# Startup of the two-layer GNN kernel: weight load order, per-block transposes of Wv feeding the Wv·Wo product, and the interleaving with the adjacency transposes

A Trainium2 kernel in Tile, reviewed for correctness before it was run.

## The reference

~~~python
import numpy as np
import jax
import jax.numpy as jnp
def _softmax(x, axis=-1):
    return jax.nn.softmax(x, axis=axis)
def _gelu(x):
    return jax.nn.gelu(x, approximate=True)
def _silu(x):
    return jax.nn.silu(x)
def _sigmoid(x):
    return jax.nn.sigmoid(x)
def _layernorm(x, axis=-1, eps=1e-5):
    m = jnp.mean(x, axis=axis, keepdims=True)
    v = jnp.var(x, axis=axis, keepdims=True)
    return (x - m) / jnp.sqrt(v + eps)
def _scatter_add(tgt, idx, src, axis=0):
    return tgt.at[idx].add(src)
def _segment_sum(src, seg, n):
    return jax.ops.segment_sum(src, seg, n)
kernel_name = 'mk_adj_preln_d2_adj_512_86c548'
def setup_inputs(seed: int = 0):
    np.random.seed(seed)
    _w = jnp.asarray
    def _rec_inputs():
        import jax
        import jax.numpy as jnp
        _gk = jax.random.key(seed)
        x = -0.0003929 + 0.9999 * jax.random.normal(jax.random.fold_in(_gk, 1), (32, 512, 512), jnp.float32)
        _w = (1.0 + jnp.arange(512, dtype=jnp.float32)) ** -0.5
        _w = _w / _w.mean()
        _pij = jnp.clip(0.0078125 * _w[:, None] * _w[None, :], 0.0, 1.0)
        _a = jax.random.uniform(jax.random.fold_in(_gk, 2), (512, 512)) < _pij
        _a = jnp.logical_or(_a, jnp.eye(512, dtype=bool))
        _af = _a.astype(jnp.float32)
        _af = _af * jax.random.uniform(jax.random.fold_in(_gk, 3), (512, 512), jnp.float32, 0.05, 1)
        adj = _af
        return x, adj
    x, adj = _rec_inputs()
    def _L0_gnn_setup():
        import jax, jax.numpy as jnp
        import numpy as np
        B, N, D, O = (8, 4096, 512, 512)
        key = jax.random.key(seed)
        k1, k2, k3, k4 = jax.random.split(key, 4)
        x = jax.random.normal(k1, (B, N, D), dtype=jnp.float32)
        adj = jax.random.uniform(k2, (N, N), dtype=jnp.float32)
        weight = jax.random.normal(k3, (D, O), dtype=jnp.float32) * 0.02
        bias = jax.random.normal(k4, (O,), dtype=jnp.float32) * 0.02
        return {'x': x, 'adj': adj, 'weight': weight, 'bias': bias}
    _L0_gnn_all = _L0_gnn_setup()
    _L0_gnn_in = {k: v for k, v in _L0_gnn_all.items() if k in ('weight', 'bias', )}
    del _L0_gnn_all
    def _L1_gnn_setup():
        import jax, jax.numpy as jnp
        import numpy as np
        B, N, D, H = (4, 2048, 512, 8)
        HD = D // H
        key = jax.random.key(seed)
        ks = jax.random.split(key, 10)
        x = jax.random.normal(ks[0], (B, N, D), dtype=jnp.float32)
        adj = (jax.random.uniform(ks[1], (N, N)) < 0.1).astype(jnp.float32)
        s = 1.0 / np.sqrt(D)
        Wq = jax.random.normal(ks[2], (D, D), dtype=jnp.float32) * s
        Wk = jax.random.normal(ks[3], (D, D), dtype=jnp.float32) * s
        Wv = jax.random.normal(ks[4], (D, D), dtype=jnp.float32) * s
        Wo = jax.random.normal(ks[5], (D, D), dtype=jnp.float32) * s
        bq = jnp.zeros((D,), jnp.float32)
        bk = jnp.zeros((D,), jnp.float32)
        bv = jnp.zeros((D,), jnp.float32)
        bo = jnp.zeros((D,), jnp.float32)
        return {'x': x, 'adj': adj, 'Wq': Wq, 'bq': bq, 'Wk': Wk, 'bk': bk, 'Wv': Wv, 'bv': bv, 'Wo': Wo, 'bo': bo}
    _L1_gnn_all = _L1_gnn_setup()
    _L1_gnn_in = {k: v for k, v in _L1_gnn_all.items() if k in ('Wq', 'bq', 'Wk', 'bk', 'Wv', 'bv', 'Wo', 'bo', )}
    del _L1_gnn_all
    return {
        "x": x,
        "adj": adj,
        "L0_gnn_weight": _L0_gnn_in["weight"],
        "L0_gnn_bias": _L0_gnn_in["bias"],
        "L1_gnn_Wq": _L1_gnn_in["Wq"],
        "L1_gnn_bq": _L1_gnn_in["bq"],
        "L1_gnn_Wk": _L1_gnn_in["Wk"],
        "L1_gnn_bk": _L1_gnn_in["bk"],
        "L1_gnn_Wv": _L1_gnn_in["Wv"],
        "L1_gnn_bv": _L1_gnn_in["bv"],
        "L1_gnn_Wo": _L1_gnn_in["Wo"],
        "L1_gnn_bo": _L1_gnn_in["bo"],
    }
def reference(x, adj, L0_gnn_weight, L0_gnn_bias, L1_gnn_Wq, L1_gnn_bq, L1_gnn_Wk, L1_gnn_bk, L1_gnn_Wv, L1_gnn_bv, L1_gnn_Wo, L1_gnn_bo):
    import jax
    import jax.numpy as jnp
    def _L0_gnn_ref(x, adj, weight, bias):
        import jax, jax.numpy as jnp
        import numpy as np
        B, N, D, O = (8, 4096, 512, 512)
        y = jnp.einsum('nm,bmd->bnd', adj, x)
        out = jnp.einsum('bnd,do->bno', y, weight) + bias
        return out
    def _L1_gnn_ref(x, adj, Wq, bq, Wk, bk, Wv, bv, Wo, bo):
        import jax, jax.numpy as jnp
        import numpy as np
        B, N, D, H = (4, 2048, 512, 8)
        HD = D // H
        b, n, d = x.shape
        q = (x @ Wq + bq).reshape(b, n, H, HD)
        k = (x @ Wk + bk).reshape(b, n, H, HD)
        v = (x @ Wv + bv).reshape(b, n, H, HD)
        scores = jnp.einsum('bqhd,bkhd->bhqk', q, k) / jnp.sqrt(jnp.float32(HD))
        scores = scores + (1.0 - adj)[None, None, :, :] * -1000000000.0
        attn = jax.nn.softmax(scores, axis=-1)
        out = jnp.einsum('bhqk,bkhd->bqhd', attn, v).reshape(b, n, d)
        return out @ Wo + bo
    h = jnp.maximum(_layernorm(x, axis=-1), 0.0)
    x = x + _L0_gnn_ref(h, adj, L0_gnn_weight, L0_gnn_bias)
    h = jnp.maximum(_layernorm(x, axis=-1), 0.0)
    x = x + _L1_gnn_ref(h, adj, L1_gnn_Wq, L1_gnn_bq, L1_gnn_Wk, L1_gnn_bk, L1_gnn_Wv, L1_gnn_bv, L1_gnn_Wo, L1_gnn_bo)
    return x
~~~

## The kernel before

This version passed the check below.

~~~python
from contextlib import ExitStack
import concourse.bass as bass
import concourse.tile as tile
from concourse import mybir
from concourse.masks import make_identity
from concourse._compat import with_exitstack
F32 = mybir.dt.float32
I32 = mybir.dt.int32
U32 = mybir.dt.uint32
AF = mybir.ActivationFunctionType
ALU = mybir.AluOpType
AX = mybir.AxisListType
PSUM = bass.MemoryType.PSUM
DRAM = bass.MemoryType.DRAM
P = 128
HD = 64
EPS = 1e-5
NEG = 1e9
ROOM = 336, 384
@with_exitstack
def gnn_two_layers(ctx: ExitStack, tc: tile.TileContext, x, adj, w0, b0, wq, bq, wk, bk, wv, bv, wo, bo, out):
    nc = tc.nc
    B, N, D = x.shape
    C = N // P
    DC = D // P
    keep = ctx.enter_context(tc.tile_pool(name="keep", bufs=1))
    def big(name):
        return keep.tile([P, C, N], F32, name=name)
    xs, hs = [big(f"x{i}") for i in range(5)], [big(f"h0_{i}") for i in range(2)]
    adjT, yT, w0_s, sel, wvo = big("adjT"), big("yT"), big("w0_s"), big("sel"), big("wvo")
    adjT_s, w0_t = (keep.tile([P, 4, 2, N // 2], F32, name=n) for n in ("adjT_s", "w0_t"))
    wv_s, wo_s = xs[3], xs[4]
    cvo = keep.tile([P, D], F32, name="cvo")
    cvo_c = keep.tile([P, DC], F32, name="cvo_c")
    b0_r = keep.tile([P, D], F32, name="b0_r")
    used = keep.tile([P, C], F32, name="used")
    before = keep.tile([P, C + 1], F32, name="before")
    idx = keep.tile([P, C, 8], U32, name="idx")
    flag = keep.tile([1, 1], I32, name="flag")
    ident = keep.tile([P, P], F32, name="ident")
    ones = keep.tile([P, P], F32, name="ones")
    mhalf = keep.tile([P, C], F32, name="mhalf")
    kept = dict(xs=xs, hs=hs, adjT=adjT, yT=yT, w0_s=w0_s, sel=sel, wv_s=wv_s, wo_s=wo_s, wvo=wvo, adjT_s=adjT_s, w0_t=w0_t,
                cvo=cvo, cvo_c=cvo_c, b0_r=b0_r, used=used, before=before, idx=idx, ident=ident, ones=ones, mhalf=mhalf)
    with ExitStack() as tmp, tc.manual_schedule():
        look = tmp.enter_context(tc.tile_pool(name="look", bufs=1))
        small = tmp.enter_context(tc.tile_pool(name="small0", bufs=4))
        ps_l = tmp.enter_context(tc.tile_pool(name="ps_l", bufs=1, space=PSUM))
        adj_s, mask = (look.tile([P, C, N], F32, name=n) for n in ("adj_s", "mask"))
        part = look.tile([P, D], F32, name="part")
        wt = [look.tile([P, DC, D], F32, name=f"wt{i}") for i in range(2)]
        bt = [look.tile([P, DC], F32, name=f"bt{i}") for i in range(2)]
        bv_c = look.tile([P, DC], F32, name="bv_c")
        wvT = yT
        def rows(w, c, n):
            return w.rearrange("(c p) o -> p c o", p=P)[:, c:c + n, :]
        for t, w in ((wv_s, wv), (wo_s, wo)):
            for c in range(DC):
                (nc.sync, nc.scalar)[c % 2].dma_start(t[:, c:c + 1, :], rows(w, c, 1))
        for t, w in ((adj_s, adj), (xs[0], x[0])):
            for c in (0, 2):
                nc.sync.dma_start(t[:, c:c + 2, :], rows(w, c, 2))
        for t, w in [(wt[0], wq), (wt[1], wk), (w0_s, w0)] + [(xs[1], x[1])] * (B > 1):
            nc.sync.dma_start(t, rows(w, 0, C))
        make_identity(nc, ident)
        nc.gpsimd.memset(ones, 1.0)
        nc.gpsimd.memset(mhalf, -0.5)
        for t, v in ((bv_c, bv), (bt[0], bq), (bt[1], bk)):
            nc.gpsimd.dma_start(t, v.rearrange("(c p) -> p c", p=P))
        first = look.tile([P, 1], F32, name="first")
        nc.scalar.activation(first, ones[:, 0:1], AF.Relu)
        def transposed(t, dst, engines):
            pts = [ps_l.tile([P, C, P], F32, name=f"pt{m}") for m in range(C)]
            for c in range(C):
                for m in range(C):
                    nc.tensor.transpose(pts[m][:, c, :], t[:, c, m * P:(m + 1) * P], ident)
                if c % 2 == 1:
                    yield
            for m in range(C):
                engines[m](dst[:, m, :], pts[m].rearrange("p c q -> p (c q)"))
            yield
        norms = [Norm(nc, small, mhalf, xs[0], hs[0], [0, 1]), Norm(nc, small, mhalf, xs[0], hs[0], [2, 3])]
        top = look.tile([P, C, 8], F32, name="top")
        def peaks(c):
            nc.vector.max(top[:, c, :], mask[:, c, :])
            nc.vector.tensor_scalar(sel[:, c, :], mask[:, c, :], top[:, c, 0:1], None, op0=ALU.is_equal)
        for _ in transposed(wv_s, wvT, (nc.scalar.copy, nc.vector.tensor_copy, nc.scalar.copy, nc.vector.tensor_copy)):
            pass
        for c in range(C):
            nc.scalar.activation(mask[:, c, :], adj_s[:, c, :], AF.Copy, bias=-1.0)
            nc.scalar.activation(mask[:, c, :], mask[:, c, :], AF.Copy, scale=NEG)
        for j in range(DC):
            if j == 0:
                nc.vector.tensor_scalar_mul(part, wo_s[:, 0, :], bv_c[:, 0:1])
            else:
                nc.vector.scalar_tensor_tensor(part, wo_s[:, j, :], bv_c[:, j:j + 1], part, op0=ALU.mult, op1=ALU.add)
        flips = transposed(adj_s, adjT, (nc.scalar.copy,) * 4)
        for i in range(DC):
            ps = ps_l.tile([P, D], F32, name="mm", bufs=2)
            for j in range(DC):
                nc.tensor.matmul(ps, wvT[:, j, i * P:(i + 1) * P], wo_s[:, j, :], start=(j == 0), stop=(j == DC - 1))
            if i == 0:
                next(flips)
                peaks(0)
                peaks(1)
            if i == 1:
                next(flips)
                for n in (0, 1):
                    norms[0].stats(n)
                norms[0].power()
                for v, r in ((b0, b0_r), (bo, cvo)):
                    nc.gpsimd.dma_start(r, bass.AP(tensor=v.tensor, offset=v.offset, ap=[[0, P], [1, D]]))
                norms[1].stats(0)
                norms[0].offset()
                norms[1].stats(1)
                norms[1].power()
            nc.scalar.copy(wvo[:, i, :].rearrange("p (c q e) -> p q c e", q=4, c=4),
                           ps.rearrange("p (q c e) -> p q c e", q=4, c=4))
            if i == 1:
                next(flips)
                norms[0].relu(0)
                norms[0].relu(1)
                peaks(2)
                norms[1].offset()
                peaks(3)
            if i == 2:
                norms[1].relu(0)
                norms[1].relu(1)
        both = look.tile([P, N], F32, name="both")
        nc.vector.tensor_add(both, sel[:, 0, :], sel[:, 1, :])
        for c in range(2, C):
            nc.vector.tensor_add(both, both, sel[:, c, :])
        gap = look.tile([P, C], F32, name="gap")
        nc.vector.tensor_sub(gap, top[:, :, 0], top[:, :, 1])
        least = look.tile([P, 1], F32, name="least")
        nc.vector.tensor_reduce(least, gap, AX.X, ALU.min)
        for i in range(4):
            sum_b(nc, adjT_s, adjT, i)
        sums = look.tile([P, 4], F32, name="sums")
        few = ps_l.tile([P, 4, C], F32, name="few")
        many = ps_l.tile([P, 4, C], F32, name="many")
        count, need, sure = (look.tile([P, 1], F32, name=n) for n in ("count", "need", "sure"))
        def squares(i):
            nc.scalar.activation(bt[i], bt[i], AF.Square, accum_out=sums[:, 2 * i + 1:2 * i + 2])
            nc.scalar.activation(wt[i], wt[i], AF.Square, accum_out=sums[:, 2 * i:2 * i + 1])
        def decide():
            nc.vector.tensor_reduce(count, many[:, 0, :], AX.X, ALU.add)
            fits = look.tile([P, 1], F32, name="fits")
            nc.vector.tensor_scalar(fits, count, float(ROOM[0]), None, op0=ALU.is_le)
            nc.vector.tensor_scalar(count, count, float(ROOM[1]), fits, op0=ALU.is_le, op1=ALU.add)
            nc.vector.tensor_reduce(need, many[:, 1, :], AX.X, ALU.add)
            nc.vector.tensor_scalar(need, need, 130.0, 1000.0, op0=ALU.mult, op1=ALU.add)
            nc.vector.tensor_tensor(sure, least, need, ALU.is_gt)
            nc.vector.tensor_mul(sure, sure, count)
        for d in range(DC):
            ps = ps_l.tile([P, N], F32, name="mm", bufs=2)
            for m in range(C):
                if d == 2 and m == 1:
                    nc.tensor.matmul(many[:, 0, :], ones, used, start=True, stop=True)
                    nc.tensor.matmul(many[:, 1, :], ones, sums, start=True, stop=True)
                if d == 3 and m == 2:
                    nc.tensor.matmul(few[0:1, 1, 0:1], sure, ones[:, 0:1], start=True, stop=True)
                if d == 3 and m == 0:
                    bias = ps_l.tile([P, D], F32, name="pt0")
                    nc.tensor.matmul(bias, ones, part, start=True, stop=True)
                nc.tensor.matmul(ps, hs[0][:, m, d * P:(d + 1) * P], adjT[:, m, :], start=(m == 0), stop=(m == C - 1))
            if d == 0:
                squares(0)
            nc.scalar.copy(yT[:, d, :], ps)
            if d == 0:
                squares(1)
                for m in range(C):
                    nc.tensor.matmul(few[:, 0, m:m + 1], both[:, m * P:(m + 1) * P], ones[:, 0:1], start=True, stop=True)
                if B > 1:
                    norms.append(Norm(nc, small, mhalf, xs[1], hs[1], range(C)))
                    norms[2].stats(0)
                nc.vector.tensor_scalar_min(used, few[:, 0, :], 1.0)
                if B > 1:
                    for c in range(1, C):
                        norms[2].stats(c)
                    norms[2].power()
                for i in range(2):
                    sum_b(nc, w0_t, w0_s, i)
                if B > 1:
                    norms[2].offset()
            if d == 2:
                decide()
                nc.vector.memset(before[:, 0:1], 0.0)
                for m in range(1, C + 1):
                    nc.vector.tensor_add(before[:, m:m + 1], before[:, m - 1:m], many[:, 0, m - 1:m])
                for c in (0, 1):
                    nc.vector.max_index(idx[:, c, :], top[:, c, :], mask[:, c, :])
        nc.vector.tensor_copy(flag, few[0:1, 1, 0:1])
        for c in (2, 3):
            nc.vector.max_index(idx[:, c, :], top[:, c, :], mask[:, c, :])
        nc.vector.tensor_add(cvo, bias, cvo)
        nc.vector.tensor_mul(part.rearrange("p (c q e) -> p c q e", q=4, c=4),
                             cvo.rearrange("p (q c e) -> p c q e", q=4, c=4),
                             ident.rearrange("p (q e) -> p q e", q=4).unsqueeze(1).broadcast_to([P, 4, 4, 32]))
        nc.vector.tensor_reduce(cvo_c, part.rearrange("p (c n) -> p c n", c=DC), AX.X, ALU.add)
        if B > 1:
            for c in range(C):
                norms[2].relu(c)
        for c in range(C):
            nc.vector.tensor_add(xs[0][:, c, :], xs[0][:, c, :], b0_r)
    single = nc.values_load(flag[0:1, 0:1])
    with tc.If(single > 2 * P - 1) as cmp:
        single_path(tc, x, wv, bv, wo, bo, out, kept, ROOM[0])
    with cmp.Else():
        with tc.If(single > P - 1) as cmp2:
            single_path(tc, x, wv, bv, wo, bo, out, kept, ROOM[1])
        with cmp2.Else():
            general_path(tc, x, adj, wq, bq, wk, bk, wv, bv, wo, bo, out, kept)
def blk(t, chunks, cols, half=256):
    return t[:, 2 * chunks:2 * chunks + 2, cols * half:(cols + 1) * half]
def sum_b(nc, s, t, i, half=256):
    b11, b12, b21, b22 = blk(t, 0, 0, half), blk(t, 0, 1, half), blk(t, 1, 0, half), blk(t, 1, 1, half)
    if i == 0:
        nc.vector.tensor_sub(s[:, 0], b12, b11)
    elif i == 1:
        nc.vector.tensor_sub(s[:, 1], b22, s[:, 0])
    elif i == 2:
        nc.vector.tensor_sub(s[:, 2], b22, b12)
    else:
        nc.vector.tensor_sub(s[:, 3], b21, s[:, 1])
class Norm:
    def __init__(self, nc, small, mhalf, src, dst, chunks):
        self.nc, self.small, self.mhalf = nc, small, mhalf
        self.src, self.dst, self.chunks = src, dst, chunks
        n = len(chunks)
        self.mv = small.tile([P, n, nc.vector.BN_AGGR_DIM], F32, name="mv")
        self.rstd = small.tile([P, n], F32, name="rstd")
        self.off = small.tile([P, n], F32, name="off")
    def stats(self, i):
        st = self.small.tile([P, self.nc.vector.BN_STATS_DIM], F32, name="st")
        self.nc.vector.bn_stats(st, self.src[:, self.chunks[i], :])
        self.nc.vector.bn_aggr(self.mv[:, i, :], st)
    def power(self):
        n = len(self.chunks)
        ve = self.small.tile([P, n], F32, name="ve")
        self.nc.vector.tensor_scalar_add(ve, self.mv[:, :, 1], EPS)
        self.nc.gpsimd.tensor_tensor(self.rstd, ve, self.mhalf[:, 0:n], ALU.pow)
    def offset(self):
        self.nc.vector.scalar_tensor_tensor(self.off, self.mv[:, :, 0], -1.0, self.rstd, op0=ALU.mult, op1=ALU.mult)
    def relu(self, i, blocks=False):
        c = self.chunks[i]
        dst, src = self.dst[:, c, :], self.src[:, c, :]
        if blocks:
            dst = dst.rearrange("p (q c e) -> p c q e", q=4, c=4)
            src = src.rearrange("p (c q e) -> p c q e", q=4, c=4)
        self.nc.scalar.activation(dst, src, AF.Relu,
                                  bias=self.off[:, i:i + 1], scale=self.rstd[:, i:i + 1])
@with_exitstack
def single_path(ctx: ExitStack, tc: tile.TileContext, x, wv, bv, wo, bo, out, kept, room):
    nc = tc.nc
    B, N, D = x.shape
    C, DC = N // P, D // P
    HALF, WIDE = N // 2, room // 2
    S = (room + 31) // 32
    xs, hs, adjT, yT, w0_s, sel, wvo, adjT_s, w0_t, cvo, cvo_c, b0_r, used, before, idx, ident, ones, mhalf = (
        kept[k] for k in ("xs", "hs", "adjT", "yT", "w0_s", "sel", "wvo", "adjT_s", "w0_t", "cvo", "cvo_c", "b0_r", "used",
                          "before", "idx", "ident", "ones", "mhalf"))
    consts = ctx.enter_context(tc.tile_pool(name="consts", bufs=1))
    work = ctx.enter_context(tc.tile_pool(name="work", bufs=1))
    small = ctx.enter_context(tc.tile_pool(name="small", bufs=4))
    ps_m = ctx.enter_context(tc.tile_pool(name="ps_m", bufs=6, space=PSUM))
    ps_t = ctx.enter_context(tc.tile_pool(name="ps_t", bufs=2, space=PSUM))
    dram = ctx.enter_context(tc.tile_pool(name="dram", bufs=3, space=DRAM))
    X, H0 = {0: xs[0], 1: xs[1]}, {0: hs[0], 1: hs[1]}
    PUT, H0S, H1, HS, HC, HT, HTS, Z, ZT, ZR = {}, {}, {}, {}, {}, {}, {}, {}, {}, {}
    def load_x(b):
        X[b] = xs[b % 5]
        for c in range(C):
            nc.sync.dma_start(X[b][:, c, :], x[b, c * P:(c + 1) * P, :])
    def sum_a(s, t, i):
        a11, a12, a21, a22 = blk(t, 0, 0), blk(t, 1, 0), blk(t, 0, 1), blk(t, 1, 1)
        if i == 0:
            nc.vector.tensor_add(s[:, 0], a21, a22)
        elif i == 1:
            nc.vector.tensor_sub(s[:, 1], s[:, 0], a11)
        elif i == 2:
            nc.vector.tensor_sub(s[:, 2], a11, a21)
        else:
            nc.vector.tensor_sub(s[:, 3], a12, s[:, 1])
    def product(a, sa, bt, sb, take, half=HALF):
        def gemm(bank, lhs, rhs, first):
            for m in range(2):
                for k in range(2):
                    nc.tensor.matmul(bank[:, m, 0:half], lhs[:, k, m * P:(m + 1) * P], rhs[:, k, :],
                                     start=(first and m == 0 and k == 0), stop=(k == 1), skip_group_check=True)
        u, v, w = None, None, None
        for piece in ("p1", "p5", "u2", "c11", "c22", "c12", "c21"):
            if piece == "p1":
                u = bank = ps_m.tile([P, 2, HALF], F32, name="mm")
                gemm(u, blk(a, 0, 0), blk(bt, 0, 0, half), True)
            elif piece == "p5":
                v = bank = ps_m.tile([P, 2, HALF], F32, name="mm")
                gemm(v, sa[:, 0], sb[:, 0], True)
            elif piece == "u2":
                bank = u
                gemm(u, sa[:, 1], sb[:, 1], False)
            elif piece == "c11":
                w = bank = ps_m.tile([P, 2, HALF], F32, name="mm")
                gemm(w, blk(a, 1, 0), blk(bt, 1, 0, half), True)
            elif piece == "c22":
                bank = u
                gemm(u, sa[:, 2], sb[:, 2], False)
            elif piece == "c12":
                bank = v
                gemm(v, sa[:, 3], blk(bt, 1, 1, half), False)
            else:
                bank = u
                gemm(u, blk(a, 1, 1), sb[:, 3], False)
            meanwhile = yield
            for f in meanwhile or ():
                f()
            take(piece, bank[:, :, 0:half])
    PLACE = {"p1": (0, 0), "p5": (1, 1), "u2": (0, 1), "c11": (0, 0), "c22": (1, 1), "c12": (0, 1), "c21": (1, 0)}
    def take_new(t):
        def take(piece, bank):
            dst = blk(t, *PLACE[piece])
            if piece in ("c11", "c22", "c12"):
                nc.vector.tensor_add(dst, bank, dst)
            else:
                nc.scalar.copy(dst, bank)
        return take
    def take_z(t):
        def take(piece, bank):
            i, k = PLACE[piece]
            dst = blk(t, i, k, WIDE)
            if piece in ("c11", "c22", "c12"):
                nc.vector.tensor_add(dst, bank, dst)
            else:
                for m in range(2):
                    nc.scalar.activation(dst[:, m, :], bank[:, m, :], AF.Identity,
                                         bias=cvo_c[:, 2 * i + m:2 * i + m + 1])
        return take
    def take_onto(t):
        def take(piece, bank):
            dst = blk(t, *PLACE[piece])
            nc.vector.tensor_add(dst, bank, dst)
        return take
    wvo_t = consts.tile([P, 4, 2, HALF], F32, name="wvo_t")
    dest = consts.tile([P, C], I32, name="dest")
    place = consts.tile([P, C], I32, name="place")
    pos = consts.tile([P, C], F32, name="pos")
    yTs = sel.rearrange("p c (a n) -> p c a n", a=2)
    num = ctx.enter_context(tc.tile_pool(name="num", bufs=1))
    upper = num.tile([P, P], F32, name="upper")
    other = num.tile([P, C], F32, name="other")
    gap = num.tile([P, 1], F32, name="gap")
    def number_rows():
        counts = ps_t.tile([P, DC, P], F32, name="pt")
        nc.tensor.matmul(counts[:, 1, 0:C], upper, used, start=True, stop=True)
        nc.tensor.matmul(counts[:, 2, 0:1], upper, ones[:, 0:1], start=True, stop=True)
        nc.vector.tensor_add(pos, counts[:, 1, 0:C], before[:, 0:C])
        for m in range(C):
            nc.vector.tensor_scalar(other[:, m:m + 1], counts[:, 2, 0:1], float(m * P), before[:, C:C + 1],
                                    op0=ALU.add, op1=ALU.add)
        nc.vector.tensor_sub(other, other, pos)
        nc.vector.tensor_sub(pos, pos, other)
        nc.vector.tensor_mul(pos, pos, used)
        nc.vector.tensor_add(pos, pos, other)
        nc.vector.tensor_copy(dest, pos)
    def places():
        table = dram.tile([N, 1], I32, name="table", bufs=1)
        nc.sync.dma_start(table.rearrange("(c p) o -> p (c o)", p=P), dest)
        return table
    def look_up(table):
        for c in range(C):
            nc.gpsimd.indirect_dma_start(
                out=place[:, c:c + 1], out_offset=None, in_=table,
                in_offset=bass.IndirectOffsetOnAxis(ap=idx[:, c, 0:1], axis=0))
    def norm(src, dst, chunks):
        return Norm(nc, small, mhalf, src, dst, chunks)
    def ln0(b):
        H0[b] = hs[b % 2]
        return norm(X[b], H0[b], range(C))
    def add_b0(b, c):
        nc.vector.tensor_add(X[b][:, c, :], X[b][:, c, :], b0_r)
    def h0_sum(b, i):
        if i == 0:
            H0S[b] = work.tile([P, 4, 2, HALF], F32, name="h0s")
        sum_a(H0S[b], H0[b], i)
    def yT_sum(b, i):
        sum_a(yTs, yT, i)
    def aggregate(b):
        return product(H0[b], H0S[b], adjT, adjT_s, take_new(yT))
    def layer0(b):
        return product(yT, yTs, w0_s, w0_t, take_onto(X[b]))
    def layer0_rows(b):
        for c in range(C):
            bank = ps_m.tile([P, D], F32, name="mm")
            for d in range(DC):
                nc.tensor.matmul(bank, yT[:, d, c * P:(c + 1) * P], w0_s[:, d, :], start=(d == 0), stop=(d == DC - 1))
            for f in (yield) or ():
                f()
            nc.vector.tensor_add(X[b][:, c, :], bank, X[b][:, c, :])
    def put_h(b, c):
        if c == 0:
            HS[b] = dram.tile([N, D], F32, name="hs")
        if b == B - 1:
            nc.sync.dma_start(HS[b].rearrange("(c p) d -> p c d", p=P)[:, c:c + 2, :], H1[b][:, c:c + 2, :])
            return
        for i in range(c, c + 2):
            stored = nc.gpsimd.indirect_dma_start(
                out=HS[b], out_offset=bass.IndirectOffsetOnAxis(ap=dest[:, i:i + 1], axis=0),
                in_=H1[b][:, i, :], in_offset=None)
            nc.gpsimd.memset(gap, 0.0)
            for other_rows in PUT.setdefault(b, []):
                tc.declare_no_dep(stored.ins, other_rows.ins, reason="other rows")
            PUT[b].append(stored)
    def get_h(b):
        HC[b] = work.tile([P, S, P], F32, name="hc")
        rows = HS[b].rearrange("(s j) (q f) -> q j s f", j=32, q=4)
        for q in range(4):
            load = nc.sync.dma_start(HC[b][32 * q:32 * q + 32, :, :], rows[q][:, 0:S, :])
            for stored in PUT[b]:
                tc.add_manual_dep(load.ins, stored.ins.name, mybir.DependencyInfo(
                    mybir.DependencyClass.Sync, mybir.DependencyReason.DATA), reason="all rows")
    def get_all(b):
        for c in range(C):
            nc.gpsimd.indirect_dma_start(
                out=hs[0][:, c, :], out_offset=None, in_=HS[b],
                in_offset=bass.IndirectOffsetOnAxis(ap=idx[:, c, 0:1], axis=0))
    def transpose_all(r):
        pt = ps_t.tile([P, DC, P], F32, name="pt")
        for d in range(DC):
            nc.tensor.transpose(pt[:, d, :], hs[0][:, r, d * P:(d + 1) * P], ident)
        nc.scalar.copy(hs[1][:, :, r * P:(r + 1) * P], pt)
    def add_cvo(b, c):
        nc.vector.tensor_add(X[b][:, c, :], X[b][:, c, :], cvo)
    def layer1_rows(b):
        for r in range(C):
            bank = ps_m.tile([P, D], F32, name="mm")
            for d in range(DC):
                if d == 2 and r + 1 < C:
                    transpose_all(r + 1)
                nc.tensor.matmul(bank, hs[1][:, d, r * P:(r + 1) * P], wvo[:, d, :], start=(d == 0), stop=(d == DC - 1))
            x_r = X[b][:, r, :].rearrange("p (q c e) -> p q c e", q=4, c=4)
            nc.vector.tensor_add(x_r, bank.rearrange("p (c q e) -> p q c e", q=4, c=4), x_r)
            nc.sync.dma_start(out[b, r * P:(r + 1) * P, :], X[b][:, r, :])
            for i in range(2):
                add_z(B - 3 + r // 2, 2 * (r % 2) + i, nc.sync if r < 2 else nc.scalar)
    def transpose_h(b, r):
        if r == 0:
            HT[b] = adjT[:, :, 0:32 * S] if b == B - 2 else work.tile([P, DC, 32 * S], F32, name="hT")
        s0, s1 = 4 * r, min(4 * r + 4, S)
        nc.vector.transpose(HT[b][:, :, 32 * s0:32 * s1].rearrange("p c (s j) -> p s c j", j=32),
                            HC[b][:, s0:s1, :].rearrange("p s (c e) -> p s c e", c=4))
    def hT_sum(b, i):
        if i == 0:
            HTS[b] = adjT_s[:, :, :, 0:WIDE] if b == B - 2 else work.tile([P, 4, 2, WIDE], F32, name="hTs")
        sum_b(nc, HTS[b], HT[b], i, WIDE)
    def layer1(b):
        ZT[b] = work.tile([P, DC, 32 * S], F32, name="h0s" if b == B - 2 else "zs")
        if room < 32 * S:
            nc.gpsimd.memset(ZT[b][:, :, room:32 * S], 0.0)
        return product(wvo, wvo_t, HT[b], HTS[b], take_z(ZT[b]), WIDE)
    def put_z(b, s0, s1):
        if b not in Z:
            Z[b] = dram.tile([32 * S, D], F32, name="z")
            ZR[b] = work.tile([P, S, P], F32, name="hc" if b == B - 2 else "zr")
        nc.vector.transpose(ZR[b][:, s0:s1, :].rearrange("p s (c e) -> p s c e", c=4),
                            ZT[b][:, :, 32 * s0:32 * s1].rearrange("p c (s j) -> p s c j", j=32))
        rows = Z[b].rearrange("(s j) (q f) -> q j s f", j=32, q=4)
        for q in range(4):
            eng = nc.scalar if q > 1 and (b, s0) in ((B - 3, 6), (B - 2, 0)) else nc.sync
            eng.dma_start(rows[q][:, s0:s1, :], ZR[b][32 * q:32 * q + 32, s0:s1, :])
    def finish(b):
        for c in range(C):
            nc.gpsimd.indirect_dma_start(
                out=X[b][:, c, :], out_offset=None, in_=Z[b],
                in_offset=bass.IndirectOffsetOnAxis(ap=place[:, c:c + 1], axis=0), compute_op=ALU.add)
    late_z = {B - 3: sel, B - 2: yT}
    def fetch(b):
        for c in range(C):
            nc.gpsimd.indirect_dma_start(
                out=late_z[b][:, c, :], out_offset=None, in_=Z[b],
                in_offset=bass.IndirectOffsetOnAxis(ap=place[:, c:c + 1], axis=0))
    def add_z(b, c, eng):
        nc.vector.tensor_add(X[b][:, c, :], late_z[b][:, c, :], X[b][:, c, :])
        eng.dma_start(out[b, c * P:(c + 1) * P, :], X[b][:, c, :])
    def store(b):
        for c in range(C):
            nc.sync.dma_start(out[b, c * P:(c + 1) * P, :], X[b][:, c, :])
    def run(steps, work_by_step):
        if steps is None:
            for todo in work_by_step:
                for f in todo:
                    f()
            return
        next(steps)
        for todo in work_by_step:
            try:
                steps.send(todo)
            except StopIteration:
                return
    with tc.manual_schedule():
        nc.gpsimd.affine_select(out=upper, in_=ones, compare_op=ALU.is_ge, fill=0.0, base=-1,
                                pattern=[[1, P]], channel_multiplier=-1)
        for b in range(B + 1):
            todo = [[] for _ in range(21)]
            def put(batch, step, f, *args):
                if 0 <= batch < B:
                    todo[step].append(lambda: f(batch, *args))
            put(b - 2, 15 if b == B - 1 else 1, fetch if b > B - 2 else finish)
            if b < 2:
                put(b + 2, 2 * b, load_x)
            if b > 0:
                put(b + 3, 15, load_x)
            for i, step in enumerate((0, 1, 2, 3) if b != 1 else (1, 2, 3, 4)):
                put(b + 1, step, h0_sum, i)
            put(b - 2, 14 if b == B - 1 else 0, put_z, 0, 6)
            if b == B - 1:
                put(b - 2, 13, put_z, 6, S)
            for r, step in enumerate((10, 11, 12) if b in (1, B - 1) else (5, 7, 8) if b < B else ()):
                put(b - 1, step, transpose_h, r)
            for c, step in enumerate((1, 3, 9, 12) if b == 0 else (9, 10, 11, 12) if b == B - 2 else (14, 15, 17, 19)):
                put(b + 1, step, add_b0, c)
            if b < B:
                H1[b] = work.tile([P, C, D], F32, name="h1")
                halves = [norm(X[b], H1[b], [0, 1]), norm(X[b], H1[b], [2, 3])]
            put(b, 6 if b > 0 else 2, lambda b: halves[0].stats(0))
            put(b, 6 if b > 0 else 2, lambda b: halves[0].stats(1))
            put(b, 6 if b > 0 else 2, lambda b: halves[0].power())
            put(b, 7 if b > 0 else 3, lambda b: halves[1].stats(0))
            put(b, 7 if b > 0 else 3, lambda b: halves[0].offset())
            put(b, 8 if b > 0 else 7, lambda b: halves[0].relu(0, b < B - 1))
            put(b, 8 if b > 0 else 7, lambda b: halves[1].stats(1))
            put(b, 8 if b > 0 else 7, lambda b: halves[1].power())
            put(b, 9 if b > 0 else 7, lambda b: halves[0].relu(1, b < B - 1))
            put(b, 9, put_h, 0)
            put(b, 9 if b > 0 else 8, lambda b: halves[1].offset())
            put(b, 10 if b > 0 else 9, lambda b: halves[1].relu(0, b < B - 1))
            put(b, 10, lambda b: halves[1].relu(1, b < B - 1))
            put(b, 11, put_h, 2)
            if b < B - 1:
                put(b - 2, 12, store)
            if b < B - 1:
                put(b, 16, get_h)
            else:
                put(b, 13, get_all)
                for c in range(C):
                    put(b, 15 + c, add_cvo, c)
            for i, step in enumerate((12, 13, 13, 14) if b in (1, B - 1) else (11, 11, 12, 12) if b < B else ()):
                put(b - 1, step, hT_sum, i)
            for i, step in enumerate((13, 13, 13, 14) if b in (0, B - 2) else (14, 15, 16, 18)):
                put(b + 1, step, yT_sum, i)
            if b < B and b != B - 2:
                put(b - 1, 20, put_z, 6, S)
            ahead = []
            put(b + 2, 8, lambda b: ahead.append(ln0(b)))
            for c, step in enumerate((9, 10, 13, 13) if b > 0 else (8, 9, 10, 11)):
                put(b + 2, step, lambda b, c: ahead[0].stats(c), c)
            put(b + 2, 14 if b > 0 else 11, lambda b: ahead[0].power())
            put(b + 2, 17 if b > 0 else 12, lambda b: ahead[0].offset())
            for c, step in enumerate((17, 18, 19, 20) if b > 0 else (12, 13, 14, 14)):
                put(b + 2, step, lambda b, c: ahead[0].relu(c), c)
            if b == 0:
                put(0, 1, lambda b: number_rows())
                for i in (2, 3):
                    put(0, 12, lambda b, i: sum_b(nc, w0_t, w0_s, i), i)
                todo[3] += todo[4] + todo[5] + todo[6]
                run(layer0_rows(0), todo[0:4])
            if b == B - 1:
                put(b, 18, lambda b: transpose_all(0))
            if b == 1:
                tables = []
                put(1, 0, lambda b: tables.append(places()))
                put(1, 16, lambda b: look_up(tables[0]))
                for i, step in enumerate((5, 5, 6, 6)):
                    put(1, step, lambda b, i: sum_a(wvo_t, wvo, i), i)
            if 0 < b < B:
                run(layer0(b), todo[0:7])
            elif b == B:
                run(None, todo[0:7])
            run(aggregate(b + 1) if b + 1 < B else layer1(b - 2) if b < B else None, todo[7:14])
            run(layer1(b - 1) if 0 < b < B and b != B - 2 else None, todo[14:21])
        layer1_rows(B - 1)
@with_exitstack
def general_path(ctx: ExitStack, tc: tile.TileContext, x, adj, wq, bq, wk, bk, wv, bv, wo, bo, out, kept):
    nc = tc.nc
    B, N, D = x.shape
    H = D // HD
    C = N // P
    DC = D // P
    assert N == 512 and D == 512 and DC == H // 2
    xs, hs, adjT, yT, w0_s, mask, wv_s, wo_s, h1s, b0_r, ident = (
        kept[k] for k in ("xs", "hs", "adjT", "yT", "w0_s", "sel", "wv_s", "wo_s", "wvo", "b0_r", "ident"))
    consts = ctx.enter_context(tc.tile_pool(name="consts", bufs=1))
    work = ctx.enter_context(tc.tile_pool(name="work", bufs=2))
    small = ctx.enter_context(tc.tile_pool(name="small", bufs=5))
    ps_s = ctx.enter_context(tc.tile_pool(name="ps_s", bufs=4, space=PSUM))
    ps_t = ctx.enter_context(tc.tile_pool(name="ps_t", bufs=2, space=PSUM))
    ps_m = ctx.enter_context(tc.tile_pool(name="ps_m", bufs=2, space=PSUM))
    X = {}
    def load_x(b):
        X[b] = xs[b % 3]
        for c in range(C):
            nc.sync.dma_start(X[b][:, c, :], x[b, c * P:(c + 1) * P, :])
    def load_w(w, name):
        t = kept[name].rearrange("p a b n -> p a (b n)")
        nc.sync.dma_start(t, w.rearrange("(c p) o -> p c o", p=P))
        return t
    def load_row(v, name):
        t = consts.tile([P, D], F32, name=name)
        nc.gpsimd.dma_start(t, bass.AP(tensor=v.tensor, offset=v.offset, ap=[[0, P], [1, D]]))
        return t
    def load_col(v, name):
        t = consts.tile([P, DC], F32, name=name)
        nc.gpsimd.dma_start(t, v.rearrange("(c p) -> p c", p=P))
        return t
    load_x(0)
    nc.scalar.dma_start(mask, adj.rearrange("(c p) m -> p c m", p=P))
    wq_s, bq_c = load_w(wq, "adjT_s"), load_col(bq, "bq_c")
    wk_s, bk_c = load_w(wk, "w0_t"), load_col(bk, "bk_c")
    bv_r, bo_r = load_row(bv, "bv_r"), load_row(bo, "bo_r")
    mhalf = consts.tile([P, 1], F32, name="mhalf")
    nc.gpsimd.memset(mhalf, -0.5)
    for c in range(C):
        nc.vector.tensor_scalar(mask[:, c, :], mask[:, c, :], 1.0, NEG, op0=ALU.subtract, op1=ALU.mult)
    def norm_relu(src, dst):
        st = small.tile([P, nc.vector.BN_STATS_DIM], F32, name="st")
        nc.vector.bn_stats(st, src)
        mv = small.tile([P, nc.vector.BN_AGGR_DIM], F32, name="mv")
        nc.vector.bn_aggr(mv, st)
        ve = small.tile([P, 1], F32, name="ve")
        nc.vector.tensor_scalar_add(ve, mv[:, 1:2], EPS)
        rstd = small.tile([P, 1], F32, name="rstd")
        nc.gpsimd.tensor_tensor(rstd, ve, mhalf, ALU.pow)
        nc.vector.tensor_scalar(dst, src, mv[:, 0:1], 0.0, op0=ALU.subtract, op1=ALU.max)
        nc.scalar.activation(dst, dst, AF.Copy, scale=rstd)
    H0, YT, H1, H1T, Q, K, V, OT = {}, {}, {}, {}, {}, {}, {}, {}
    def ln0(b, c):
        if c == 0:
            H0[b] = hs[0]
        norm_relu(X[b][:, c, :], H0[b][:, c, :])
        nc.gpsimd.tensor_add(X[b][:, c, :], X[b][:, c, :], b0_r)
    def aggregate(b, d):
        if d == 0:
            YT[b] = hs[1]
        ps = ps_m.tile([P, N], F32, name="mm")
        for m in range(C):
            nc.tensor.matmul(ps, H0[b][:, m, d * P:(d + 1) * P], adjT[:, m, :], start=(m == 0), stop=(m == C - 1))
        nc.scalar.copy(YT[b][:, d, :], ps)
    def layer0(b, c):
        ps = ps_m.tile([P, D], F32, name="mm")
        for d in range(DC):
            nc.tensor.matmul(ps, YT[b][:, d, c * P:(c + 1) * P], w0_s[:, d, :], start=(d == 0), stop=(d == DC - 1))
        nc.vector.tensor_add(X[b][:, c, :], ps, X[b][:, c, :])
        H1[b, c] = h1s[:, c, :]
        norm_relu(X[b][:, c, :], H1[b, c])
        nc.gpsimd.tensor_add(X[b][:, c, :], X[b][:, c, :], bo_r)
    def transpose_h(b, c):
        if c == 0:
            H1T[b] = hs[1]
        pt = ps_t.tile([P, DC, P], F32, name="pt")
        for d in range(DC):
            nc.tensor.transpose(pt[:, d, :], H1[b, c][:, d * P:(d + 1) * P], ident)
        nc.vector.tensor_copy(H1T[b][:, :, c * P:(c + 1) * P], pt)
    def query(b, o):
        if o == 0:
            Q[b] = work.tile([P, DC, N], F32, name="q")
        ps = ps_m.tile([P, N], F32, name="mm")
        for d in range(DC):
            nc.tensor.matmul(ps, wq_s[:, d, o * P:(o + 1) * P], H1T[b][:, d, :], start=(d == 0), stop=(d == DC - 1))
        nc.vector.tensor_scalar(Q[b][:, o, :], ps, bq_c[:, o:o + 1], HD ** -0.5, op0=ALU.add, op1=ALU.mult)
    def key(b, o):
        if o == 0:
            K[b] = work.tile([P, DC, N], F32, name="k")
        ps = ps_m.tile([P, N], F32, name="mm")
        for d in range(DC):
            nc.tensor.matmul(ps, wk_s[:, d, o * P:(o + 1) * P], H1T[b][:, d, :], start=(d == 0), stop=(d == DC - 1))
        nc.scalar.activation(K[b][:, o, :], ps, AF.Identity, bias=bk_c[:, o:o + 1])
    def value(b, c):
        if c == 0:
            V[b] = work.tile([P, C, D], F32, name="v")
        ps = ps_m.tile([P, D], F32, name="mm")
        for d in range(DC):
            nc.tensor.matmul(ps, H1T[b][:, d, c * P:(c + 1) * P], wv_s[:, d, :], start=(d == 0), stop=(d == DC - 1))
        nc.vector.tensor_add(V[b][:, c, :], ps, bv_r)
    E, PT = {}, {}
    STEPS = C * H // 4
    TILES = [(0, 0), (0, 1), (1, 0), (1, 1)]
    def where(g):
        b, r = divmod(g, STEPS)
        p, r = divmod(r, C // 2)
        return b, p, 2 * r
    def scores(g):
        b, p, c0 = where(g)
        tiles = []
        for dc, s in TILES:
            c, rows = c0 + dc, slice(s * HD, (s + 1) * HD)
            ps = ps_s.tile([P, N], F32, name="s")
            nc.tensor.matmul(ps, Q[b][rows, p, c * P:(c + 1) * P], K[b][rows, p, :], start=True, stop=True)
            tiles.append(ps)
        for (dc, s), ps in zip(TILES, tiles):
            e = work.tile([P, N], F32, name="e", bufs=7)
            nc.vector.tensor_add(e, ps, mask[:, c0 + dc, :])
            nmax = small.tile([P, 1], F32, name="nmax")
            nc.vector.tensor_reduce(nmax, e, AX.X, ALU.max, negate=True)
            rs = small.tile([P, 1], F32, name="rs")
            nc.scalar.activation(e, e, AF.Exp, bias=nmax, accum_out=rs)
            ri = small.tile([P, 1], F32, name="ri")
            nc.vector.reciprocal(ri, rs)
            nc.vector.tensor_scalar_mul(e, e, ri)
            E[g, dc, s] = e
    def transpose_p(g, dc, s):
        b, p, c0 = where(g)
        c = c0 + dc
        if c == 0:
            PT[b, p, s] = work.tile([P, C, N], F32, name="pT", bufs=2)
        e = E.pop((g, dc, s))
        pt = ps_t.tile([P, C, P], F32, name="pt")
        for k in range(C):
            nc.tensor.transpose(pt[:, k, :], e[:, k * P:(k + 1) * P], ident)
        nc.scalar.copy(PT[b, p, s][:, :, c * P:(c + 1) * P], pt)
    def attend(b, p):
        if p == 0:
            OT[b] = yT
        ps = ps_m.tile([P, N], F32, name="mm")
        for k in range(C):
            for s in range(2):
                h = 2 * p + s
                nc.tensor.matmul(ps[s * HD:(s + 1) * HD, :], V[b][:, k, h * HD:(h + 1) * HD], PT[b, p, s][:, k, :],
                                 start=(k == 0), stop=(k == C - 1))
        nc.scalar.copy(OT[b][:, p, :], ps)
    def project(b, c):
        ps = ps_m.tile([P, D], F32, name="mm")
        for d in range(DC):
            nc.tensor.matmul(ps, OT[b][:, d, c * P:(c + 1) * P], wo_s[:, d, :], start=(d == 0), stop=(d == DC - 1))
        nc.vector.tensor_add(X[b][:, c, :], ps, X[b][:, c, :])
        nc.sync.dma_start(out[b, c * P:(c + 1) * P, :], X[b][:, c, :])
    plan = {}
    def at(first, piece, ahead, n=4):
        for i in range(n):
            plan.setdefault(divmod(first + i, 4), []).append((piece, ahead, i))
    at(0, aggregate, 1)
    at(4, project, -1)
    at(8, lambda b, i: load_x(b), 2, n=1)
    at(8, layer0, 1)
    at(14, transpose_h, 1)
    at(18, query, 1)
    at(22, key, 1)
    at(26, value, 1)
    at(20, ln0, 2)
    for c in range(C):
        ln0(0, c)
    if B > 1:
        load_x(1)
    for piece in (aggregate, layer0, transpose_h, query, key, value):
        for i in range(4):
            piece(0, i)
    if B > 1:
        for c in range(C):
            ln0(1, c)
    for g in range(B * STEPS + STEPS):
        b, r = divmod(g, STEPS)
        if b < B:
            scores(g)
        for slot, tile_ in enumerate(TILES):
            done = g - 1
            if 0 <= done < B * STEPS:
                transpose_p(done, *tile_)
            for piece, ahead, i in plan.get((r, slot), ()):
                if (b < B and 0 <= b + ahead < B) or (b == B and ahead == -1):
                    piece(b + ahead, i)
        done = g - 1
        if 0 <= done < B * STEPS and done % (C // 2) == C // 2 - 1:
            attend(*where(done)[:2])
_INS = ["x", "adj", "L0_gnn_weight", "L0_gnn_bias", "L1_gnn_Wq", "L1_gnn_bq", "L1_gnn_Wk", "L1_gnn_bk",
        "L1_gnn_Wv", "L1_gnn_bv", "L1_gnn_Wo", "L1_gnn_bo"]
_OUTS = [((32, 512, 512), "float32")]
def kernel(**inputs):
    import numpy as _np
    import concourse.bacc as _bacc
    import concourse.tile as _tile
    from concourse import mybir as _mybir
    from concourse.bass_utils import run_bass_kernel_spmd as _run
    nc = _bacc.Bacc("TRN2", target_bir_lowering=False, num_devices=1)
    arrays, args = {}, []
    for name in _INS:
        a = _np.ascontiguousarray(inputs[name])
        arrays[f"in_{name}_dram"] = a
        args.append(nc.dram_tensor(f"in_{name}_dram", a.shape, _mybir.dt.from_np(a.dtype), kind="ExternalInput").ap())
    for i, (shape, dtype) in enumerate(_OUTS):
        dt = _mybir.dt.from_np(_np.dtype(dtype))
        args.append(nc.dram_tensor(f"out_{i}_dram", shape, dt, kind="ExternalOutput").ap())
    with _tile.TileContext(nc) as tc:
        gnn_two_layers(tc, *args)
    r = _run(nc, [arrays], core_ids=[0])
    got = tuple(r.results[0][f"out_{i}_dram"] for i in range(len(_OUTS)))
    return got[0]
~~~

## The change

The change shortens the startup, in which TensorE used to transpose Wv whole before the Wv·Wo product could begin. The first row block of Wv and all of Wo are loaded first, and the later Wv blocks follow. Each block `i` is turned by `turn(i)` and multiplied at once, with `turn(i + 1)` issued in the middle of product `i`. The mask scaling, bias partial sums, adjacency transposes and first layer norm are spread over the four products so that ScalarE and VectorE stay busy.

~~~diff
--- before.py
+++ after.py
@@ -53,11 +53,11 @@
         bv_c = look.tile([P, DC], F32, name="bv_c")
         wvT = yT
         def rows(w, c, n):
             return w.rearrange("(c p) o -> p c o", p=P)[:, c:c + n, :]
-        for t, w in ((wv_s, wv), (wo_s, wo)):
-            for c in range(DC):
-                (nc.sync, nc.scalar)[c % 2].dma_start(t[:, c:c + 1, :], rows(w, c, 1))
+        for i, (t, w, c) in enumerate([(wv_s, wv, 0)] + [(wo_s, wo, c) for c in range(DC)] +
+                                      [(wv_s, wv, c) for c in range(1, DC)]):
+            (nc.sync, nc.scalar)[i % 2].dma_start(t[:, c:c + 1, :], rows(w, c, 1))
         for t, w in ((adj_s, adj), (xs[0], x[0])):
             for c in (0, 2):
                 nc.sync.dma_start(t[:, c:c + 2, :], rows(w, c, 2))
         for t, w in [(wt[0], wq), (wt[1], wk), (w0_s, w0)] + [(xs[1], x[1])] * (B > 1):
@@ -68,43 +68,53 @@
         for t, v in ((bv_c, bv), (bt[0], bq), (bt[1], bk)):
             nc.gpsimd.dma_start(t, v.rearrange("(c p) -> p c", p=P))
         first = look.tile([P, 1], F32, name="first")
         nc.scalar.activation(first, ones[:, 0:1], AF.Relu)
-        def transposed(t, dst, engines):
+        def transposed(t, dst):
             pts = [ps_l.tile([P, C, P], F32, name=f"pt{m}") for m in range(C)]
             for c in range(C):
                 for m in range(C):
                     nc.tensor.transpose(pts[m][:, c, :], t[:, c, m * P:(m + 1) * P], ident)
                 if c % 2 == 1:
                     yield
             for m in range(C):
-                engines[m](dst[:, m, :], pts[m].rearrange("p c q -> p (c q)"))
+                nc.scalar.copy(dst[:, m, :], pts[m].rearrange("p c q -> p (c q)"))
             yield
+        def turn(i):
+            pt = ps_l.tile([P, C, P], F32, name=f"pt{i}")
+            for j in range(DC):
+                nc.tensor.transpose(pt[:, j, :], wv_s[:, i, j * P:(j + 1) * P], ident)
+            (nc.scalar.copy, nc.scalar.copy, nc.vector.tensor_copy, nc.vector.tensor_copy)[i](
+                wvT[:, :, i * P:(i + 1) * P], pt)
+        def scale(c):
+            nc.scalar.activation(mask[:, c, :], adj_s[:, c, :], AF.Copy, bias=-1.0)
+            nc.scalar.activation(mask[:, c, :], mask[:, c, :], AF.Copy, scale=NEG)
         norms = [Norm(nc, small, mhalf, xs[0], hs[0], [0, 1]), Norm(nc, small, mhalf, xs[0], hs[0], [2, 3])]
         top = look.tile([P, C, 8], F32, name="top")
         def peaks(c):
             nc.vector.max(top[:, c, :], mask[:, c, :])
             nc.vector.tensor_scalar(sel[:, c, :], mask[:, c, :], top[:, c, 0:1], None, op0=ALU.is_equal)
-        for _ in transposed(wv_s, wvT, (nc.scalar.copy, nc.vector.tensor_copy, nc.scalar.copy, nc.vector.tensor_copy)):
-            pass
-        for c in range(C):
-            nc.scalar.activation(mask[:, c, :], adj_s[:, c, :], AF.Copy, bias=-1.0)
-            nc.scalar.activation(mask[:, c, :], mask[:, c, :], AF.Copy, scale=NEG)
-        for j in range(DC):
+        def bias_part(j):
             if j == 0:
                 nc.vector.tensor_scalar_mul(part, wo_s[:, 0, :], bv_c[:, 0:1])
             else:
                 nc.vector.scalar_tensor_tensor(part, wo_s[:, j, :], bv_c[:, j:j + 1], part, op0=ALU.mult, op1=ALU.add)
-        flips = transposed(adj_s, adjT, (nc.scalar.copy,) * 4)
+        flips = transposed(adj_s, adjT)
+        turn(0)
         for i in range(DC):
             ps = ps_l.tile([P, D], F32, name="mm", bufs=2)
             for j in range(DC):
+                if j == 2 and i + 1 < DC:
+                    turn(i + 1)
                 nc.tensor.matmul(ps, wvT[:, j, i * P:(i + 1) * P], wo_s[:, j, :], start=(j == 0), stop=(j == DC - 1))
             if i == 0:
+                for j in range(DC):
+                    bias_part(j)
+            if i == 1:
                 next(flips)
                 peaks(0)
                 peaks(1)
-            if i == 1:
+            if i == 2:
                 next(flips)
                 for n in (0, 1):
                     norms[0].stats(n)
                 norms[0].power()
@@ -115,16 +125,18 @@
                 norms[1].stats(1)
                 norms[1].power()
             nc.scalar.copy(wvo[:, i, :].rearrange("p (c q e) -> p q c e", q=4, c=4),
                            ps.rearrange("p (q c e) -> p q c e", q=4, c=4))
-            if i == 1:
+            if i < 2:
+                scale(2 * i)
+                scale(2 * i + 1)
+            if i == 2:
                 next(flips)
                 norms[0].relu(0)
                 norms[0].relu(1)
                 peaks(2)
                 norms[1].offset()
                 peaks(3)
-            if i == 2:
                 norms[1].relu(0)
                 norms[1].relu(1)
         both = look.tile([P, N], F32, name="both")
         nc.vector.tensor_add(both, sel[:, 0, :], sel[:, 1, :])
~~~

## The check

The check is the build for the chip, then a run in the instruction-level simulator with its race detector on. The run must end, and the outputs must be finite and agree with the reference within bounds. The ways it can end:

A. it passes
B. a data race: two accesses to the same memory (SBUF, PSUM or DRAM) that nothing orders, a PSUM bank conflict among them
C. a semaphore race: a wait that different increments can meet, or an increment or clear that is not ordered with a wait and can change what the wait sees
D. deadlock or hang: instructions wait on each other for ever, whether the build finds the cycle, the simulator stops, or the run times out
E. NaN or inf turns up in an output or on the way
F. wrong values: finite, but they differ from the reference by more than the check allows
G. a read of memory that was never written or still holds another tile's data, or an access out of bounds
H. the build refuses the kernel: no space, an operand or instruction that the hardware rules do not allow, or a check of the builder such as low-precision accumulation
I. the chip stops the program with an error

## The review, before the run

**PSUM slots in `ps_l` (highest risk).** The pool has `bufs=1`. Its tags are `pt0` to `pt3` at one 2 KiB bank each, `mm` with `bufs=2`, `few` and `many`. That makes 4 + 2 + 2 = 8 banks, all that a partition has (the Trainium skill, "PSUM — Partial Sum Buffer"). No tag has a spare slot. `turn` takes `name=f"pt{i}"` and `transposed` takes `name=f"pt{m}"`, so the two share slots.

The order in which the code issues work to TensorE is:

- Before the loop: `turn(0)` writes `pt0`.
- `i=0`, `j=2`: `turn(1)` writes `pt1`.
- `i=1`, `j=2`: `turn(2)` writes `pt2`. After the product, the first `next(flips)` starts the generator. It creates new `pt0` to `pt3` and writes chunks `c=0,1` of all four.
- `i=2`, `j=2`: `turn(3)` creates another `pt3` and transposes into it.
- `i=2`, after the product: the second `next(flips)` writes chunks `c=2,3` into the generator's `pt3`.
- `i=2`, after the `wvo` copy: the third `next(flips)` runs `nc.scalar.copy(dst[:, m, :], ...)`, the generator's last use of `pt3`.

`pt0` to `pt2` are safe: the copy in each of `turn(0)` to `turn(2)` is the last use and needs nothing issued later. `pt3` is not safe. The generator's tile holds the only slot from its first write at `i=1` until the ScalarE copies at the end of `i=2`. `turn(3)` asks for that slot in between.

The first transpose of `turn(3)` therefore waits for the release, the release waits for the copy, and the copy waits for the transposes of `c=2,3`. Those transposes stand behind `turn(3)` on TensorE. The block runs under `tc.manual_schedule()`, and its hand-made interleaving makes sense only if the written order is kept per engine. With that order this is a cycle, which the build should report.

The only escape is a scheduler that pulls the ready transposes of `c=2,3` ahead of the blocked `turn(3)`. No data dependency forbids that, so a free scheduler would pass.

The old code had no such overlap. It exhausted the `wv_s` generator before creating `flips`, and it made no other `pt` tile until `bias`, after `flips` had finished.

**Layout of `wvT`.** `turn(i)` puts Wv[i·128+q, j·128+p] at `pt[p, j, q]` and copies it to `wvT[:, :, i*P:(i+1)*P]`. The product reads `wvT[:, j, i*P:(i+1)*P]`. This equals the old layout. Product `i` needs only block `i`, which was turned earlier.

**Open accumulation group.** The transposes of `turn(i + 1)` run between `j=1` and `j=2` of the `mm` group. They write another bank, so the bits of the open group stay intact.

**Generator count.** The yields come after `c=1`, after `c=3` and after the copies. Three `next` calls match.

**Mask.** `scale(0)` and `scale(1)` are issued at `i=0`, before `peaks(0)` and `peaks(1)` at `i=1`. `scale(2)` and `scale(3)` are issued at `i=1`, before `peaks(2)` and `peaks(3)` at `i=2`. No unwritten read.

**`part`.** All four `bias_part(j)` calls come at `i=0`, in order. The bias matmul comes much later. Reusing `j` after the inner loop is harmless.

**Loads.** The new list has 1 + 4 + 3 = 8 loads and covers every chunk of `wv_s` and `wo_s` once. Queue order affects only timing.

**`yT` as `wvT`.** The later `nc.scalar.copy(yT[:, d, :], ps)` follows all Wv·Wo products, and the tracked dependencies order it.

**Norms.** The order `stats`, `power`, `offset`, `relu` is preserved for both halves. `hs[0]` is complete before the aggregation reads it.

**Numerics.** The same products and sums are formed, so the results would not change.

The place that deserves the least trust is `turn(3)` at `i=2`, between the first and second `next(flips)`.

Chances: A 10, B 1, C 1, D 83, E 0, F 1, G 2, H 2, I 0.

Forecast: D.

## The result

The version deadlocked.

~~~text
DeadlockException: Deadlock detected!
Tile pt3_196 (needed by I-197, InstMatmult from kernel.py::85) is waiting for a slot of tag 'pt3' (without tag= or offset=, a tile's tag is its name) of pool 'ps_l' (bufs=1); all of that tag's slots are held by pt3_175.
If the tiles on a line above must be live at the same time, raise bufs= for their tag or give some of them another tag.
  line 802, in kernel: with _tile.TileContext(nc) as tc:
~~~

## The repair

A later version passed the same check. Against the failing version:

~~~diff
--- before.py
+++ after.py
@@ -103,8 +103,8 @@
         for i in range(DC):
             ps = ps_l.tile([P, D], F32, name="mm", bufs=2)
             for j in range(DC):
-                if j == 2 and i + 1 < DC:
-                    turn(i + 1)
+                if (i, j) in ((0, 2), (1, 0), (1, 2)):
+                    turn(1 + i + j // 2 * i)
                 nc.tensor.matmul(ps, wvT[:, j, i * P:(i + 1) * P], wo_s[:, j, :], start=(j == 0), stop=(j == DC - 1))
             if i == 0:
                 for j in range(DC):
~~~

## Why

The fault is that `turn(3)` and the adjacency generator share tag `pt3` while the generator is half done. The lines are `pt = ps_l.tile([P, C, P], F32, name=f"pt{i}")` in `turn`, `pts = [ps_l.tile([P, C, P], F32, name=f"pt{m}") for m in range(C)]` in `transposed`, and `if j == 2 and i + 1 < DC:` with `turn(i + 1)` in the product loop. A tile's tag is its name, and `ps_l` has `bufs=1`, so `pt3` has one slot.

Only two tiles named `pt3` exist in the pool. `transposed` is now called once, for `flips`, and `turn` uses the name only for `i` equal to 3. In code order:

1. **Holder's first writes.** At `i=1`, after the product, the first `next(flips)` makes the generator's four tiles. It transposes chunks `c=0,1` into each and stops at the first `yield`.
2. **Waiter.** At `i=2`, `j=2`, `turn(3)` makes a second `pt3` and transposes into it.
3. **Holder's remaining work.** At `i=2`, after the product, the second `next(flips)` transposes chunks `c=2,3`. After the `wvo` copy, the third one issues `nc.scalar.copy(dst[:, m, :], pts[m].rearrange("p c q -> p (c q)"))`, the last use of the tile.

The waiter comes after the holder's first write and before its last use. `turn(3)` needs the slot, the slot is freed only after that ScalarE copy, and the copy needs the transposes of `c=2,3`. Those transposes stand behind `turn(3)` on TensorE.

The tool names the same pair: `pt3_196` waits and `pt3_175` holds. Counting lines from the diff's hunk headers, line 85 of the new file is the `nc.tensor.transpose(pt[:, j, :], ...` inside `turn`. The waiter is therefore `turn(3)`'s tile and the holder is the generator's.

The repair replaces the condition with `if (i, j) in ((0, 2), (1, 0), (1, 2)):` and the call with `turn(1 + i + j // 2 * i)`. The argument works out as follows:

| (i, j) | Argument | Call |
|---|---|---|
| (0, 2) | 1+0+0 | `turn(1)` |
| (1, 0) | 1+1+0 | `turn(2)` |
| (1, 2) | 1+1+1 | `turn(3)` |

All four blocks are now turned before the first `next(flips)`. Each generator tile then waits only for a copy whose inputs were issued earlier. This cures the cycle, because the two lifetimes of `pt3` no longer overlap. The part that does so is moving `turn(3)` from `i=2` to `i=1`. Moving `turn(2)` to `(1, 0)` spreads the two turns over one product. Leaving it at `(1, 2)` beside `turn(3)` should also build (not run).

Of the tool's hints, a higher `bufs=` or a new tag does not fit as the pool stands. `pt0` to `pt3`, two `mm` slots, `few` and `many` already take 8 banks. Giving `turn(3)`'s tile an existing tag that is still idle then, `few` or `many`, would need no further bank (not run).

The new load order, `scale`, `bias_part` and the later places of `peaks` and `norms` are unchanged in the passing version, and the cycle contains none of them.

The message shows the waiter and the holder but not the queue between them. That `tc.manual_schedule()` keeps TensorE in code order is inferred from the cycle and not printed. Whether the failing version had any later fault is moot: the repaired one passed with all its other lines.

## On a chip

The build stops, so no program reaches a chip. If a program were emitted in this order with the same waits, TensorE would stand at `turn(3)` for ever: the Trainium skill, "TensorE: Matmul & The Clock Gate", says matmuls keep program order and only weight loads are pulled ahead. That is reasoned from the page and the code and was not run.

## The review in hindsight

The review named the fault, the place and the letter. The deciding step was listing the uses of `pt0` to `pt3` in code order, across `turn` and the three `next(flips)` calls. It then asked for each tag whether the holder's last use needs anything issued later. That separated `pt0` to `pt2`, whose copies need nothing later, from `pt3`: "`turn(3)` asks for that slot in between."

Its bank count of 4 + 2 + 2 also showed that no tag could be given a further slot. The comparison with the old code, which drained the `wv_s` generator before creating `flips`, showed that the overlap was new.

One point stayed open: whether the scheduler might pull the transposes of `c=2,3` ahead of `turn(3)`. The review left 10 on a pass for it, and the build showed that this did not happen. That is a fair doubt and not a flaw.

## What to carry to other kernels

When transposes or other PSUM work are interleaved by hand, list the tiles of each tag from first write to last use in code order and compare the count of live tiles with `bufs`. A generator that yields between a tile's first write and its last use keeps that tile's slot over every instruction issued between those `next` calls. A helper that builds tile names from an index can collide with it in a single trip, so check every value of the index. Before planning to raise `bufs`, add up the banks: here all 8 were taken, and the repair moved the work instead.
